# A change to a kernel

A Trainium2 kernel in Tile for eight cores. Each change is traced through the code before it is run; then its result is given, and at the end why.

## The inputs

From the reference program:

~~~python
kernel_name = 'mk_vit_tower_postln_d1_tok_img768_r4_ef3a3f'
~~~

The reference program's inputs, by name, type and shape, before any split over the cores:

~~~text
x: bfloat16 [32, 3, 64, 64]
L0_tok_W: bfloat16 [192, 768]
L0_tok_b: bfloat16 [192]
L0_attn_in_proj_w: bfloat16 [4, 768, 192]
L0_attn_conv_w: bfloat16 [4, 384, 4]
L0_attn_conv_b: bfloat16 [4, 384]
L0_attn_x_proj_w: bfloat16 [4, 44, 384]
L0_attn_dt_proj_w: bfloat16 [4, 384, 12]
L0_attn_dt_proj_b: bfloat16 [4, 384]
L0_attn_A_log: bfloat16 [4, 384, 16]
L0_attn_D_param: bfloat16 [4, 384]
L0_attn_out_proj_w: bfloat16 [4, 192, 384]
L0_attn_ln_g: bfloat16 [4, 192]
L0_attn_ln_b: bfloat16 [4, 192]
L0_ffn_Wr: bfloat16 [8, 192]
L0_ffn_Wi: bfloat16 [8, 768, 192]
L0_ffn_bi: bfloat16 [8, 768]
L0_ffn_Wo: bfloat16 [8, 192, 768]
L0_ffn_bo: bfloat16 [8, 192]
~~~

## The kernel

This version passes the check below. Parts that the changes do not touch are left out, as marked.

~~~python
import struct
import concourse.bass as bass
import concourse.tile as tile
from concourse import mybir
BF = mybir.dt.bfloat16
F32 = mybir.dt.float32
ACT = mybir.ActivationFunctionType
ALU = mybir.AluOpType
PSUM = bass.MemoryType.PSUM
L = 4
DM = 192
DI = 384
NST = 16
R = 12
NTOK = 64
NH = 2
TT = NTOK // NH
NS = TT // 16
GROUPS = [list(range(8))]
def input_shard_spec():
    ax = ("core_a", "core_b", "hbm")
    return {
        "x": (ax, None, None, None),
        "L0_ffn_Wi": (ax, None, None),
        "L0_ffn_bi": (ax, None),
        "L0_ffn_Wo": (ax, None, None),
    }
def kernel(tc, ins, outs):
    nc = tc.nc
    V, S, G, T = nc.vector, nc.scalar, nc.gpsimd, nc.tensor
# ... lines 31 to 34 left out
    with ExitStack() as ctx:
        const = ctx.enter_context(tc.tile_pool(name="const", bufs=1))
        xr = const.tile([12, 4096], BF, name="xr")
        tokw = const.tile([96, 2, 768], BF, name="tokw")
        inw = const.tile([128, 6, DM], BF, name="inw")
        convw = const.tile([128, L, 3, 4], BF, name="convw")
        xpw = const.tile([44, L, DI], BF, name="xpw")
        dtw = const.tile([128, L, 3, R], BF, name="dtw")
        dtb = const.tile([128, L, 3], BF, name="dtb")
        cb = const.tile([128, L, 3], BF, name="cb")
        alog = const.tile([128, L, 3, NST], BF, name="alog")
        dpar = const.tile([128, L, 3], BF, name="dpar")
        lng = const.tile([96, L, 2], BF, name="lng")
        lnb = const.tile([96, L, 2], BF, name="lnb")
        rows = const.tile([1, DM], BF, name="rows")
        my_in = const.tile([128, 3, DM], BF, name="my_in")
        my_out = const.tile([96, 2, DI], BF, name="my_out")
        my_outh = const.tile([96, DI], BF, name="my_outh")
        wi = const.tile([128, 6, DM], BF, name="wi")
        wo = const.tile([96, 2, 768], BF, name="wo")
        wr = const.tile([8, DM], BF, name="wr")
        bo = const.tile([8, DM], BF, name="bo")
        wiT = const.tile([128, 2, 768], BF, name="wiT")
        def ld(out, in_, q=nc.sync):
            q.dma_start(out=out, in_=in_)
# ... lines 60 to 84 left out
        EN = mybir.EngineType
        ctx.enter_context(tc.manual_schedule(engines={EN.PE, EN.Activation, EN.DVE, EN.Pool}))
        S.preload_act_table_set("natural_log_exp_and_others")
        hsend = [const.tile([97, 2, TT], BF, name=f"hsend{h}") for h in range(NH)]
        hall = [const.tile([128, 8, 2, TT], BF, name=f"hall{h}") for h in range(NH)]
        identf = const.tile([128, 128], F32, name="identf")
        ident = const.tile([128, 128], BF, name="ident")
        G.memset(identf[:], 0.0)
        G.affine_select(out=identf[:], in_=identf[:], compare_op=ALU.not_equal, fill=1.0, base=0,
                        pattern=[[-1, 128]], channel_multiplier=1)
        V.tensor_copy(ident[:], identf[:])
        ones = const.tile([1, NTOK], BF, name="ones")
        V.memset(ones[:], 1.0)
        nmean = const.tile([96, 96], BF, name="nmean")
        V.memset(nmean[:], -1.0 / DM)
        ones97 = const.tile([97, 96], BF, name="ones97")
        V.memset(ones97[:], 1.0)
        onesf = const.tile([96, 96], F32, name="onesf")
        V.memset(onesf[:], 1.0)
        eps = const.tile([128, 1], F32, name="eps")
# ... lines 105 to 107 left out
        xpad, dA, dblS, sqt = [], [], [], []
        for h in range(NH):
            xp_ = const.tile([128, 3, NS, 19], BF, name=f"xpad{h}")
            V.memset(xp_[:], 0.0)
            xpad.append(xp_)
            da_ = const.tile([128, 3, NST, NS, 16], F32, name=f"dA{h}")
            G.memset(da_[:, :, :, :, 0], 0.0)
            dA.append(da_)
            dblS.append(const.tile([32, TT], BF, name=f"dblS{h}"))
            sq_ = const.tile([97, 2, TT], BF, name=f"sqt{h}")
# ... lines 118 to 123 left out
        tokT = const.tile([128, 6, DM], BF, name="tokT")
        pT = const.tile([128, 2, 4, 3, 16], BF, name="pT")
        inwT = const.tile([96, 2, 768], BF, name="inwT")
        xpwT = const.tile([128, L, 3, 32], BF, name="xpwT")
        dtwT = const.tile([44, L, 3, 128], BF, name="dtwT")
        wcT = const.tile([128, L, 3, DI], BF, name="wcT")
        cdbT = const.tile([3, L, 2, 128], BF, name="cdbT")
        diag = const.tile([128, L, 3, 128, 5], BF, name="diag")
        identE = const.tile([128, 128, 5], BF, name="identE")
        cw5 = const.tile([128, L, 3, 5], BF, name="cw5")
        eA = const.tile([128, L, 3, NST], F32, name="eA")
        woT = const.tile([128, 6, DM], BF, name="woT")
        wrT = const.tile([96, 2, 8], F32, name="wrT")
        wshi = const.tile([96, 2 * DI], BF, name="wshi")
        walli = const.tile([96, 8, 2 * DI], BF, name="walli")
        wsho = const.tile([128, 3, 96], BF, name="wsho")
        wallo = const.tile([128, 8, 3, 96], BF, name="wallo")
        x0f = const.tile([96, 2, NTOK], F32, name="x0f")
        xT0 = const.tile([96, 2, NTOK], BF, name="xT0")
        hv = const.tile([96, 2, NTOK], F32, name="hv")
        hTf = const.tile([96, 2, NTOK], F32, name="hTf")
        work = ctx.enter_context(tc.tile_pool(name="work", bufs=2))
        big = ctx.enter_context(tc.tile_pool(name="big", bufs=1))
        with ExitStack() as mctx:
            psX = mctx.enter_context(tc.tile_pool(name="psX", bufs=1, space=PSUM))
            psB = mctx.enter_context(tc.tile_pool(name="psB", bufs=2, space=PSUM))
            pm_, py_, zo_ = [], [], []
            for h in range(NH):
                pm_.append(psX.tile([128, 512], F32, name=f"pm{h}"))
                py_.append(psX.tile([128, 512], F32, name=f"py{h}"))
                zo_.append(psX.tile([128, 512], F32, name=f"zo{h}"))
            tt = lambda e, o, a, b, op: e.tensor_tensor(out=o, in0=a, in1=b, op=op)
            sel = const.tile([32, NST], BF, name="sel")
            sel2 = const.tile([32, 2, 128], BF, name="sel2")
            selc = const.tile([32, 2], F32, name="selc")
            xr2 = const.tile([12, 4, 4, 256], BF, name="xr2")
            pp = psB.tile([128, 2, 16, 12], BF, name="B", tag="B")
            for hy in range(4):
                (S.copy if hy == 1 else V.tensor_copy)(xr2[:, hy].rearrange("p w (y x) -> p w y x", y=16), xr[:, hy * 1024:(hy + 1) * 1024].rearrange("p (y w x) -> p w y x", y=16, w=4))
            for hy in (0, 2, 1, 3):
                for wx in range(4):
                    for yh in range(2):
                        T.transpose(pp[:, yh, hy * 4 + wx, :], xr2[:, hy, wx, yh * 128:(yh + 1) * 128], ident[0:12, 0:12])
            V.tensor_copy(pT[:].rearrange("p h b c t -> p h t (b c)"), pp[:])
            V.tensor_copy(identE[:], ident[:].unsqueeze(2).to_broadcast([128, 128, 5]))
            for k in range(6):
                cc, yh = k // 2, k % 2
                if k % 3 == 0:
                    tw = (py_[1] if k else zo_[1])[:, 0:288].bitcast(BF).rearrange("p (k d) -> p k d", k=3)
                for e in range(2):
                    src = tokw[:, e, :].rearrange("p (y x c) -> p c y x", y=16, x=16)[:, cc, yh * 8:(yh + 1) * 8, :]
                    T.transpose(tw[:, k % 3, e * 96:(e + 1) * 96], src, ident[0:96, 0:96])
                if k == 2:
                    S.copy(tokT[:, 0:3, :], tw)
                if k == 5:
                    V.tensor_copy(tokT[:, 3:6, :], tw)
            blkI = const.tile([3, 3, TT], BF, name="blkI")
            V.tensor_copy(blkI[:], ident[0:3, 0:3].unsqueeze(2).to_broadcast([3, 3, TT]))
            def prep_sel():
                V.tensor_tensor(out=sel[:], in0=ident[0:32, 0:16], in1=ident[0:32, 16:32], op=ALU.add)
                V.reduce_sum(selc[:, 0:1], identf[0:32, 0:16], axis=mybir.AxisListType.X)
                V.reduce_sum(selc[:, 1:2], identf[0:32, 16:32], axis=mybir.AxisListType.X)
                V.tensor_copy(sel2[:], selc[:].unsqueeze(2).to_broadcast([32, 2, 128]))
            def embed():
                t = psB.tile([96, 2, NTOK], F32, name="B", tag="B")
                for c in range(2):
                    for k in range(6):
                        T.matmul(t[:, c, :], lhsT=tokT[:, k, c * 96:(c + 1) * 96], rhs=pT[:, k % 2, :, k // 2, :], start=k == 0, stop=False)
                    T.matmul(t[:, c, :], lhsT=rows[:, c * 96:(c + 1) * 96], rhs=ones[:], start=False, stop=True)
                S.copy(xT0[:], t[:])
                return t
            def prep_in0(s):
                bank = (py_[0], pm_[1])[s]
                t = bank[0:96, 0:384].bitcast(BF).rearrange("p (c e) -> p c e", c=2)
                for c in range(2):
                    for e in range(3):
                        T.transpose(t[:, c, e * 128:(e + 1) * 128], inw[:, s * 3 + e, c * 96:(c + 1) * 96], ident[:])
                return lambda: V.tensor_copy(inwT[:, :, s * DI:(s + 1) * DI], t)
            def prep_cw():
                G.tensor_copy(cw5[:, :, :, 0:4], convw[:])
                G.tensor_copy(cw5[:, :, :, 4], dpar[:])
            def prep_bi():
                G.memset(wiT[96:128], 0.0)
                ld(wiT[96:97, 0, :].rearrange("o (f p) -> o f p", f=6), ins["L0_ffn_bi"].rearrange("o (p f) -> o f p", p=128))
            def prep_diag(l, c, e):
                tt(e, diag[:, l, c], identE[:], cw5[:, l, c, :].unsqueeze(1).to_broadcast([128, 128, 5]), ALU.mult)
            def prep_cdb(l):
                t = (psB.tile([128, 512], F32, name="B", tag="B") if l else zo_[0])[0:3, 0:128].bitcast(BF).rearrange("p (j d) -> p j d", j=2)
                T.transpose(t[:, 0, :], cb[:, l, :], ident[:])
                T.transpose(t[:, 1, :], dtb[:, l, :], ident[:])
                return lambda: S.copy(cdbT[:, l], t)
            def prep_xp():
                t = psB.tile([128, L * 3, 32], BF, name="B", tag="B")
                for l in range(L):
                    for c in range(3):
                        T.transpose(t[:, l * 3 + c, :], xpw[0:32, l, :].rearrange("e (p c) -> e c p", c=3)[:, c, :], ident[0:32, 0:32])
                return lambda: V.tensor_copy(xpwT[:].rearrange("p l c e -> p (l c) e"), t[:])
            def prep_dt(l0, l1):
                t = py_[l0 // 2][:, 0:384].bitcast(BF).rearrange("p (l c d) -> p l c d", l=2, c=3) if l0 else psB.tile([64, 2, 3, 128], BF, name="B", tag="B")
                for l in range(l0, l1):
                    for c in range(3):
                        T.transpose(t[32:44, l - l0, c, :], dtw[:, l, c, :], ident[:])
                return lambda: V.tensor_copy(dtwT[32:44, l0:l1], t[32:44, 0:l1 - l0])
            def prep_wc(l, c, e):
                t = psB.tile([128, DI], F32, name="B", tag="B") if l else (py_[0], py_[1], zo_[1])[c][:, 0:DI]
                T.matmul(t[:], lhsT=xpw[32:44, l, :].rearrange("e (p c) -> e c p", c=3)[:, c, :], rhs=dtwT[32:44, l].rearrange("r e d -> r (e d)"), start=True, stop=True)
                if l == 0:
                    return t
                return lambda: S.copy(wcT[:, l, c, :], t[:])
            def prep_A():
                G.tensor_scalar(out=eA[:], in0=alog[:], scalar1=80.0, scalar2=None, op0=ALU.min)
            def prep_out(bank):
                ta = bank[:, 0:3 * 96].rearrange("p (c d) -> p c d", c=3)
                for c in range(3):
                    for o in range(2):
                        T.matmul(ta[:, c, :], lhsT=my_out[:, o, :].rearrange("e (p c) -> e c p", c=3)[:, c, :], rhs=nmean[:], start=c + o == 0, stop=False, skip_group_check=True)
                    T.matmul(ta[:, c, :], lhsT=my_outh[:].rearrange("e (p c) -> e c p", c=3)[:, c, :], rhs=ident[0:96, 0:96], start=False, stop=True, skip_group_check=True)
                return lambda: S.copy(wsho[:], ta)
            def prep_in_shard():
                t = zo_[1][0:96, 0:DI].bitcast(BF).rearrange("p (c e) -> p c e", c=2)
                for c in range(2):
                    for e in range(3):
                        T.transpose(t[:, c, e * 128:(e + 1) * 128], my_in[:, e, c * 96:(c + 1) * 96], ident[:])
                return lambda: S.copy(wshi[:].rearrange("p (c e) -> p c e", c=2), t)
            cx = ExitStack()
            ccs = {}
            def open_cc():
                ccs["cc"] = cx.enter_context(tc.collective(replica_groups=GROUPS, shared_outs=[walli[:], wallo[:]], sems=2))
            def send_in():
                cc = ccs["cc"]
                ccs["inc"] = cc.remote_dma_broadcast_einops(walli[:], wshi[:], remote_sem=cc.sems[0], repeat="R p f -> S p R f")
            def send_out():
                cc = ccs["cc"]
                ccs["inco"] = cc.remote_dma_broadcast_einops(wallo[:], wsho[:], remote_sem=cc.sems[1], repeat="R p c f -> S p R c f")
            def wait_in():
                ccs["cc"].wait_inc(ccs["cc"].sems[0], ccs["inc"], acquire=[walli[:]])
                cx.close()
            def wait_out():
                ccs["cc"].wait_inc(ccs["cc"].sems[1], ccs["inco"], acquire=[wallo[:]])
            def w_in(l, s, c, e):
                if l == 0:
                    return inwT[:, c, s * DI + e * 128:s * DI + (e + 1) * 128]
                return walli[0:96, 2 * l + s, c * DI + e * 128:c * DI + (e + 1) * 128]
            st = {}
            def layer(l, h):
                pm, py, zo = pm_[h], py_[h], zo_[h]
                seq = lambda a: a.rearrange("p e (s t) -> p e s t", s=NS)
                blk = lambda b, i: b[:, i * 3 * TT:(i + 1) * 3 * TT].rearrange("p (e t) -> p e t", e=3)
# ... lines 272 to 274 left out
                p_sy, p_sg = zo[0:96, 7 * TT:8 * TT], zo[0:96, 6 * TT:7 * TT]
                p_o = zo[0:96, 3 * TT:5 * TT].rearrange("p (c t) -> p c t", c=2)
                p_db = zo[0:32, 5 * TT:6 * TT]
                W = lambda shape, dt_, nm: (big if nm in ("E", "bc", "dtA", "dBu", "hs") else work).tile(shape, dt_, name=nm, tag=f"{nm}{h}")
                q = dict(st=st)
                sgx, sgz = W([128, 3, TT], F32, "sgx"), W([128, 3, TT], F32, "sgz")
                xc, zs, sz, yz, u = (W([128, 3, TT], BF, n) for n in ("xc", "zs", "sz", "yz", "u"))
                sa, sl, su, sm, sr, dt = (W([128, 3, TT], F32, n) for n in ("sa", "sl", "su", "sm", "sr", "dt"))
                E = W([32, NST, TT], BF, "E")
                bc = W([128, 2, NST, TT], BF, "bc")
                dtA = W([128, 3, NST, NS, 15], F32, "dtA")
                dBu, hs = W([128, 3, NST, TT], BF, "dBu"), W([128, 3, NST, TT], BF, "hs")
                X, Xb, Y = W([96, 2, TT], F32, "X"), W([96, 2, TT], BF, "Xb"), W([96, 2, TT], F32, "Y")
                pg, rs, ln, d = W([96, 2, TT], BF if l == L - 1 else F32, "pg"), W([96, TT], F32, "rs"), W([96, TT], F32, "ln"), W([96, 2, TT], BF, "d")
                st[l, h] = (Xb, Y, d)
                if l:
                    pXb, pY, pd = st[l - 1, h]
                pb = {}
                E40 = 2.3538526683702e17
                gb = lambda a: a[:, l, :].unsqueeze(2).to_broadcast([96, 2, TT])
                def proj(s, dst, x, first, last):
                    for c in range(2):
                        for e in range(3):
                            T.matmul(dst[:, e, :], lhsT=w_in(l, s, c, e), rhs=x[:, c, :], start=first and c + e == 0, stop=last and c == 1, skip_group_check=True)
                def initx(e):
                    proj(0, p_xi, pXb if l else xT0[:, :, h * TT:(h + 1) * TT], True, l == 0)
                    for j in range(2):
                        T.matmul(pm[:, (1 + j) * 3 * TT:(2 + j) * 3 * TT], lhsT=cdbT[:, l, j, :], rhs=blkI[:].rearrange("k e t -> k (e t)"), start=False, stop=False, skip_group_check=True)
                def conv(e):
                    for c in range(3):
                        for k in range(4):
                            T.matmul(seq(p_cv)[:, c], lhsT=diag[:, l, c, :, k], rhs=xpad[h][:, c, :, k:k + 16], start=False, stop=k == 3, skip_group_check=True)
                def wdt(eng):
                    for c in range(3):
                        for e in range(3):
                            T.matmul(p_dt[:, e, :], lhsT=wcT[:, l, c, e * 128:(e + 1) * 128], rhs=xc[:, c, :], start=False, stop=c == 2, skip_group_check=True)
                def xproj(e):
                    for c in range(3):
                        T.matmul(p_db, lhsT=xpwT[:, l, c, :], rhs=xc[:, c, :], start=False, stop=c == 2, skip_group_check=True)
                def expand(j):
                    pb[j] = psB.tile([128, NST, TT], F32, name="B", tag="B")
                    T.matmul(pb[j][:], lhsT=sel2[:, j, :], rhs=E[:], start=True, stop=True)
                def mk_dtA(c, n0, n1, e):
                    tt(e, dtA[:, c, n0:n1], seq(dt[:])[:, c, :, 1:16].unsqueeze(1).to_broadcast([128, n1 - n0, NS, 15]),
                       eA[:, l, c, n0:n1].unsqueeze(2).unsqueeze(3).to_broadcast([128, n1 - n0, NS, 15]), ALU.mult)
                def mk_dA(c, n0, n1):
                    act(dA[h][:, c, n0:n1, :, 1:16], dtA[:, c, n0:n1], ACT.Exp, scale=-1.0)
                def scan(c, n0, n1):
                    V.tensor_tensor_scan(out=hs[:, c, n0:n1].rearrange("p n t -> p (n t)"),
                                         data0=dA[h][:, c, n0:n1].rearrange("p n s t -> p (n s t)"),
                                         data1=dBu[:, c, n0:n1].rearrange("p n t -> p (n t)"),
                                         initial=0.0, op0=ALU.mult, op1=ALU.add)
                def skip_D(e):
                    for c in range(3):
                        T.matmul(p_y[:, c, :], lhsT=diag[:, l, c, :, 4], rhs=xc[:, c, :], start=c == 0, stop=False, skip_group_check=True)
                def ysum(c, n0, n1):
                    for n in range(n0, n1):
                        T.matmul(p_y[:, c, :], lhsT=ident[:], rhs=dBu[:, c, n, :], start=False, stop=n == NST - 1, skip_group_check=True)
                def oproj(c0, c1):
                    for c in range(c0, c1):
                        for o in range(2):
                            T.matmul(p_o[:, o, :], lhsT=wallo[:, 2 * l + o, c, :], rhs=yz[:, c, :], start=False, stop=c == 2, skip_group_check=True)
                def ssum(e):
                    for c in range(2):
                        T.matmul(p_ss, lhsT=ones97[:], rhs=sqt[h][:, c, :], start=False, stop=c == 1, skip_group_check=True)
                def mk_X(e):
                    if l:
                        tt(e, X[:], pY[:], pd[:], ALU.add)
                    else:
                        tt(e, X[:], x0f[:, :, h * TT:(h + 1) * TT], gb(lnb), ALU.add)
                def mk_Y(e):
                    if l < L - 1:
                        tt(e, Y[:], X[:], lnb[:, l + 1, :].unsqueeze(2).to_broadcast([96, 2, TT]), ALU.add)
                    else:
                        tt(e, Y[:], X[:], x0f[:, :, h * TT:(h + 1) * TT], ALU.add)
                        for c in range(2):
                            T.matmul(p_sy, lhsT=onesf[:], rhs=Y[:, c, :], start=False, stop=c == 1, skip_group_check=True)
                def center():
                    V.scalar_tensor_tensor(out=Y[:], in0=p_sy.unsqueeze(1).to_broadcast([96, 2, TT]), scalar=-1.0 / DM, in1=Y[:], op0=ALU.mult, op1=ALU.add)
                def mk_pg(e):
                    tt(V, pg[:], p_o, gb(lng), ALU.mult)
                    if l == L - 1:
                        for c in range(2):
                            T.matmul(p_sg, lhsT=ones97[0:96], rhs=pg[:, c, :], start=False, stop=c == 1, skip_group_check=True)
                def mk_d(e):
                    tt(V, d[:], pg[:], rs[:].unsqueeze(1).to_broadcast([96, 2, TT]), ALU.mult)
                pc = W([96, 2, TT], F32, "pc") if l == L - 1 else None
                def fin0():
                    V.scalar_tensor_tensor(out=pc[:], in0=p_sg.unsqueeze(1).to_broadcast([96, 2, TT]), scalar=-1.0 / DM, in1=pg[:], op0=ALU.mult, op1=ALU.add)
                    tt(V, pc[:], pc[:], rs[:].unsqueeze(1).to_broadcast([96, 2, TT]), ALU.mult)
                    tt(V, hv[:, :, h * TT:(h + 1) * TT], pc[:], Y[:], ALU.add)
                hq = W([96, 2, TT], BF, "hq") if l == L - 1 else None
                p_sq = py[0:96, 4 * TT:5 * TT]
                def fin1():
                    act(hq[:], hv[:, :, h * TT:(h + 1) * TT], ACT.Square)
                def fin2():
                    for c in range(2):
                        T.matmul(p_sq, lhsT=ones97[0:96], rhs=hq[:, c, :], start=c == 0, stop=c == 1)
                def fin3():
                    act(ln[:], p_sq, ACT.Ln, scale=1.0 / DM, bias=eps[0:96])
                    act(rs[:], ln[:], ACT.Exp, scale=-0.5)
                def fin4():
                    rb = rs[:].unsqueeze(1).to_broadcast([96, 2, TT])
                    tt(V, hsend[h][0:96], hv[:, :, h * TT:(h + 1) * TT], rb, ALU.mult)
                    tt(V, hTf[:, :, h * TT:(h + 1) * TT], hv[:, :, h * TT:(h + 1) * TT], rb, ALU.mult)
                stt = V.scalar_tensor_tensor
                half = {"": (0, NST), "a": (0, NST // 2), "b": (NST // 2, NST)}
                f = {
# ... lines 383 to 393 left out
                    "Xb": lambda e: e.tensor_copy(Xb[:], X[:]) if l < L - 1 else None,
                    "Y": mk_Y,
                    "zd": lambda e: proj(1, p_z, pd, False, True) if l else None,
                    "reluz": lambda e: act(sgz[:], p_z, ACT.Relu, bias=1.0, scale=0.025),
                    "expz": lambda e: act(sgz[:], sgz[:], ACT.Exp, scale=-40.0),
                    "lnz": lambda e: act(sgz[:], sgz[:], ACT.Ln, bias=1.0, scale=E40),
                    "exp2z": lambda e: act(sgz[:], sgz[:], ACT.Exp, scale=-1.0),
                    "zs": lambda e: S.copy(zs[:], p_z),
                    "sz": lambda e: tt(e, sz[:], zs[:], sgz[:], ALU.mult),
                    "wdt": wdt,
                    "xproj": xproj,
                    "dblS": lambda e: S.copy(dblS[h][:], p_db),
                    "E": lambda e: tt(e, E[:], dblS[h][:].unsqueeze(1).to_broadcast([32, NST, TT]), sel[:].unsqueeze(2).to_broadcast([32, NST, TT]), ALU.mult),
                    "Abs": lambda e: act(sa[:], p_dt, ACT.Abs),
                    "expd": lambda e: act(sa[:], sa[:], ACT.Exp, scale=-1.0),
                    "su": lambda e: V.tensor_scalar(out=su[:], in0=sa[:], scalar1=1.0, scalar2=1.0, op0=ALU.add, op1=ALU.subtract),
                    "sm": lambda e: stt(out=sm[:], in0=p_dt, scalar=0.0, in1=sa[:], op0=ALU.max, op1=ALU.add),
                    "lnd": lambda e: act(sl[:], sa[:], ACT.Ln, bias=1.0),
                    "sr": lambda e: tt(e, sr[:], sm[:], su[:], ALU.subtract),
                    "dt": lambda e: tt(e, dt[:], sl[:], sr[:], ALU.add),
                    "exB": lambda e: expand(0),
                    "bcB": lambda e: S.copy(bc[:, 0], pb[0][:]),
                    "exC": lambda e: expand(1),
                    "bcC": lambda e: S.copy(bc[:, 1], pb[1][:]),
                    "u": lambda e: tt(e, u[:], dt[:], xc[:], ALU.mult),
                    "skipD": skip_D,
                    "yz01": lambda e: tt(V, yz[:, 0:2], p_y[:, 0:2], sz[:, 0:2], ALU.mult),
                    "yz2": lambda e: tt(V, yz[:, 2], p_y[:, 2], sz[:, 2], ALU.mult),
                    "o01": lambda e: oproj(0, 2),
                    "o2": lambda e: oproj(2, 3),
                    "sq": lambda e: act(sqt[h][0:96], p_o, ACT.Square),
                    "pg": mk_pg,
                    "ss": ssum,
                    "ln": lambda e: act(ln[:], p_ss, ACT.Ln, scale=1.0 / DM),
                    "rs": lambda e: act(rs[:], ln[:], ACT.Exp, scale=-0.5),
                    "d": mk_d,
# ... lines 430 to 440 left out
                return f
            def prep_wi(c, bank):
                t = bank[0:96, 0:DI].bitcast(BF)
                for f in range(6):
                    T.transpose(t[:, f * 128:(f + 1) * 128], wi[:, f, c * 96:(c + 1) * 96], ident[:])
                return lambda: S.copy(wiT[0:96, c, :], t)
            def prep_wo(g, n, bank):
                t = bank[:, 0:n * 96].bitcast(BF).rearrange("p (f d) -> p f d", f=n)
                for f in range(n):
                    for o in range(2):
                        T.transpose(t[:, f, o * 96:(o + 1) * 96], wo[:, o, :].rearrange("e (p f) -> e f p", f=6)[:, g + f, :], ident[0:96, 0:96])
                return lambda: V.tensor_copy(woT[:, g:g + n, :], t) if g else S.copy(woT[:, g:g + n, :], t)
            def prep_wr(bank):
                t = bank[0:96, 496:504].bitcast(BF).rearrange("p (c e) -> p c e", c=2)
                for c in range(2):
                    T.transpose(t[:, c, :], wr[:, c * 96:(c + 1) * 96], ident[0:8, 0:8])
                return lambda: V.tensor_copy(wrT[:], t)
            psb = lambda: psB.tile([128, 512], F32, name="B", tag="B")
            ORDER = [
                ("initx", -0.46, T), ("projd", 0.00, T), ("xpad", 0.36, S), ("conv", 0.65, T),
                ("relux", 1.46, S), ("expx", 1.74, S), ("initz", 0.98, T), ("lnx", 2.05, S),
                ("exp2x", 2.37, S), ("zd", 1.14, T), ("xc", 2.70, V), ("xproj", 2.98, T),
                ("dblS", 3.28, S), ("wdt", 3.08, T), ("reluz", 3.36, S), ("E", 3.66, G),
                ("Abs", 3.55, S), ("expz", 3.68, S), ("expd", 3.86, S), ("lnd", 4.17, S),
                ("sm", 4.17, V), ("su", 4.34, V), ("sr", 4.59, V), ("lnz", 4.35, S),
                ("dt", 4.88, V), ("Xn", 4.91, G), ("exB", 4.76, T), ("bcB", 5.39, S),
                ("dtA0a", 5.21, G), ("dtA2", 5.29, V), ("u", 5.86, V), ("dtA0b", 5.75, G),
                ("skipD", 5.57, T), ("exC", 6.25, T), ("exp2", 5.98, S), ("dtA1", 6.49, G),
                ("dBu1", 7.43, G), ("zs", 6.56, S), ("exp0a", 6.82, S), ("dBu2", 6.26, V),
                ("exp0b", 7.12, S), ("dBu0", 6.60, V), ("scan2b", 7.06, V), ("scan0", 7.65, V),
                ("exp1", 7.67, S), ("bcC", 8.17, S), ("hC2b", 8.81, G), ("scan1", 8.76, V),
                ("exp2z", 9.73, S), ("y2b", 9.51, T), ("hC0", 9.41, G), ("sz", 10.52, G),
                ("hC1", 10.05, V), ("y1", 10.54, T), ("scan2a", 10.38, V), ("y0", 11.08, T),
                ("Y", 11.84, G), ("hC2a", 11.09, V), ("y2a", 11.62, T), ("yz01", 12.23, V),
                ("yz2", 12.37, V), ("o01", 12.49, T), ("o2", 12.65, T), ("sq", 13.05, S),
                ("ss", 13.33, T), ("pg", 13.31, V), ("Xb", 13.47, G), ("ln", 13.66, S),
                ("rs", 13.89, S), ("d", 14.15, V),
            ]
            P = 7.18
            ff = [const.tile([128, 6, 8 * TT], BF, name=f"ff{h}") for h in range(NH)]
            part = [const.tile([96, 2, 8 * TT], BF, name=f"part{h}") for h in range(NH)]
            got = [const.tile([96, 8, 2, TT], BF, name=f"got{h}") for h in range(NH)]
            banks = [[(b, o) for b in (pm_[0], py_[0], zo_[0]) for o in (0, 256)],
                     [(py_[1], 0), (pm_[1], 0), (pm_[0], 0), (py_[0], 0), (zo_[0], 0), (py_[1], 256)]]
            def mm1(h, f):
                b, o = banks[h][f]
                for c in range(2):
                    T.matmul(b[:, o:o + 256].rearrange("p (r t) -> p r t", r=8), lhsT=wiT[:, c, f * 128:(f + 1) * 128], rhs=hall[h][:, :, c, :], start=c == 0, stop=c == 1)
            def gelu(h, f):
                b, o = banks[h][f]
                act(ff[h][:, f, :], b[:, o:o + 256], ACT.Gelu)
            def mm2(h, f):
                for o in range(2):
                    first = f == 0 and (o == 0 or h == 1)
                    T.matmul(pn[h][o], lhsT=woT[:, f, o * 96:(o + 1) * 96], rhs=ff[h][:, f, :], start=first, stop=f == 5, skip_group_check=True)
            fx = ExitStack()
            def send_h(h):
                if h == 0:
                    ccs["h"] = fx.enter_context(tc.collective(replica_groups=GROUPS, shared_outs=[a[0:97] for a in hall], sems=2))
                cc = ccs["h"]
                ccs["h", h] = cc.remote_dma_broadcast_einops(hall[h][0:97], hsend[h][:], remote_sem=cc.sems[h], repeat="R p c t -> S p R c t")
            def wait_h(h):
                ccs["h"].wait_inc(ccs["h"].sems[h], ccs["h", h], acquire=[hall[h][0:97]])
                if h:
                    fx.close()
            wps = []
            def warm(n):
                if not wps:
                    wps.append(psB.tile([128, 512], F32, name="B", tag="B"))
                for _ in range(n):
                    T.matmul(wps[0][:, 0:128], lhsT=ident[:], rhs=wcT[:, 0, 0, 0:128], start=True, stop=True)
            wc0, ev = [], {}
            prog = [
                (3.305, lambda: ev.update(d1=prep_dt(1, 2))),
                (3.9, lambda: ev["d1"]()),
                (P + 1.45, lambda: ev.update(d2=prep_dt(2, 4))),
                (8.77, lambda: ev["d2"]()),
                (2.712, lambda: prep_diag(2, 1, V)),
                (2.713, lambda: prep_diag(2, 2, V)),
                (P + 1.6, lambda: ev.update(cdb1=prep_cdb(1))),
                (P + 2.72, lambda: ev["cdb1"]()),
                (2 * P + 3.25, lambda: ev.update(cdb2=prep_cdb(2))),
                (2 * P + 4.54, lambda: ev["cdb2"]()),
                (4 * P + 3.25, lambda: ev.update(cdb3=prep_cdb(3))),
                (4 * P + 4.54, lambda: ev["cdb3"]()),
                (7 * P + 12.66, lambda: warm(3)),
                (7 * P + 14.16, lambda: send_h(0)),
                (7 * P + 14.161, lambda: wait_h(0)),
# ... lines 529 to 531 left out
                (-2.1, open_cc),
                (-2.0, prep_cw),
                (-0.75, prep_bi),
                (P + 8.77, lambda: prep_diag(2, 0, V)),
                (3.31, lambda: ev.update(o1=prep_out(py_[1]))),
                (4.5, lambda: ev["o1"]()),
                (5.0, send_out),
                (5.6, lambda: ev.update(sh=prep_in_shard())),
                (7.55, lambda: ev["sh"]()),
                (8.9, send_in),
                (-1.95, lambda: prep_diag(0, 0, V)),
                (-1.94, lambda: prep_diag(0, 1, V)),
                (-1.97, lambda: [prep_diag(1, c, G) for c in range(2)]),
                (-1.985, lambda: prep_in0(0)()),
                (-1.8, lambda: prep_diag(0, 2, V)),
                (-1.5, lambda: ev.update(x0=embed())),
                (-1.2, lambda: prep_cdb(0)()),
                (-1.1, lambda: prep_dt(0, 1)()),
                (-1.0, lambda: V.tensor_copy(x0f[:], ev["x0"][:])),
                (-0.9, prep_sel),
                (-0.8, prep_A),
                (-0.79, lambda: prep_diag(1, 2, G)),
                (0.64, lambda: wc0.append(prep_wc(0, 0, None))),
                (0.66, lambda: wc0.extend(prep_wc(0, c, None) for c in (1, 2))),
                (0.67, lambda: ev.update(xp=prep_xp())),
                (0.68, lambda: V.tensor_copy(wcT[:, 0, 0, :], wc0[0])),
                (0.69, lambda: V.tensor_copy(wcT[:, 0, 1, :], wc0[1])),
                (4 * P + 8.77, lambda: prep_diag(3, 0, V)),
                (3 * P + 8.77, lambda: prep_diag(3, 2, V)),
                (0.7, lambda: ev["xp"]()),
                (0.672, lambda: ev.update(in1=prep_in0(1))),
                (2.38, lambda: S.copy(wcT[:, 0, 2, :], wc0[2])),
                (0.705, lambda: ev["in1"]()),
                (0.5, lambda: act(eA[:], eA[:], ACT.Exp)),
                (2 * P + 8.77, lambda: prep_diag(3, 1, V)),
                (13.1, wait_in),
                (12.3, wait_out),
            ]
            for i, (k, t0, t1) in enumerate([(k + j, *t) for k in (1, 3, 5) for j, t in ((0, (1.5, 2.71)), (0, (3.2, 4.53)), (1, (1.5, 2.71)))]):
                prog.append((k * P + t0, lambda i=i: ev.update({i: prep_wc(1 + i // 3, i % 3, S)})))
                prog.append((k * P + t1, lambda i=i: ev[i]()))
            for t0, t1, k, g in [(6.9, 8.66, "wi0", lambda: prep_wi(0, pm_[0])), (8.66, 9.9, "wi1", lambda: prep_wi(1, psb())),
                                 (9.6, 10.0, "wo0", lambda: prep_wo(0, 4, psb())), (12.66, 13.34, "wo1", lambda: prep_wo(4, 2, pm_[0])),
                                 (12.67, 13.35, "wr", lambda: prep_wr(pm_[0]))]:
                prog.append((7 * P + t0, lambda k=k, g=g: ev.update({k: g()})))
                prog.append((7 * P + t1, lambda k=k: ev[k]()))
            for l in range(L):
                for h in range(NH):
                    f = layer(l, h)
                    for n, t, e in ORDER:
                        if l == 0 and n == "initx":
                            t = -0.05
                        if l == 0 and n == "initz":
                            t = max(t, 3.29 if h == 0 else 0.0)
                        if l == 0 and h == 0 and n in ("zd", "reluz", "expz", "lnz"):
                            t += 0.7
                        if l == L - 1 and n == "ss":
                            t = 13.30
                        if l == L - 1 and n == "pg":
                            prog.append((7 * P + 12.375 if h == 0 else 7 * P + t + 0.001, f["center"]))
                        if l == L - 1 and n == "d":
                            for k, dt in enumerate((12.38, 12.6, 13.335, 13.9, 14.151)):
                                prog.append((7 * P + (dt if h == 0 else t + 0.01 * k), f["fin"][k]))
                            continue
                        prog.append(((2 * l + h) * P + t, lambda g=f[n], e=e: g(e)))
            prog.sort(key=lambda e: e[0])
            for _, f in prog:
                f()
            send_h(1)
            wait_h(1)
            S.preload_act_table_set("gelu_and_others")
            pnA = psB.tile([96, 2, 8 * TT], F32, name="B", tag="B")
# ... lines 604 to 608 left out
            lg = const.tile([NTOK, 8], F32, name="lg")
            mx = const.tile([NTOK, 8], F32, name="mx")
            sm2 = const.tile([NTOK, 1], F32, name="sm2")
            ex = const.tile([NTOK, 8], F32, name="ex")
            wgt = const.tile([NTOK, 8], BF, name="wgt")
# ... lines 614 to 637 left out
            wT = const.tile([8, NTOK], BF, name="wT")
# ... lines 639 to 644 left out
            wb = const.tile([96, 8, NTOK], BF, name="wb")
# ... lines 646 to 653 left out
            prod = [const.tile([96, 8, 2, TT], BF, name=f"prod{h}") for h in range(NH)]
# ... lines 655 to 664 left out
            def layernorm(dst, src):
                st = work.tile([NTOK, 6], F32, name="st", tag="st")
                mv = work.tile([NTOK, 3], F32, name="mv", tag="mv")
                V.bn_stats(st[:], src)
                V.bn_aggr(mv[:, 0:2], st[:])
                act(mv[:, 2:3], mv[:, 1:2], ACT.Ln, bias=eps[0:NTOK])
                act(mv[:, 2:3], mv[:, 2:3], ACT.Exp, scale=-0.5)
                V.tensor_scalar(out=dst, in0=src, scalar1=mv[:, 0:1], scalar2=mv[:, 2:3], op0=ALU.subtract, op1=ALU.mult)
            res = const.tile([NTOK, DM], BF, name="res")
            layernorm(res[:], pf)
            every = const.tile([NTOK, 8, DM], BF, name="every")
# ... lines 676 to 681 left out
~~~

## The check

Each version is built for the chip and then run in the instruction-level simulator with its race detector on. The run must end, and the outputs must be finite and agree with the reference within bounds. A version can fail by a data race, a semaphore race, a deadlock, NaN or inf, wrong values, a read of memory that it has not written, or a refusal by the build. The simulator fills memory that was never written with NaN and refuses most reads of bytes that still belong to an earlier tile. Tile gives a tile its slot at its first write; tiles of one tag take their slots in the order in which the code first writes them, while other ready work may be reordered; a deadlock over slots is found when the kernel is built.

## Change 1, to the kernel above

~~~diff
--- before.py
+++ after.py
@@ -153,9 +153,6 @@
                 py_.append(psX.tile([128, 512], F32, name=f"py{h}"))
                 zo_.append(psX.tile([128, 512], F32, name=f"zo{h}"))
             tt = lambda e, o, a, b, op: e.tensor_tensor(out=o, in0=a, in1=b, op=op)
-            sel = const.tile([32, NST], BF, name="sel")
-            sel2 = const.tile([32, 2, 128], BF, name="sel2")
-            selc = const.tile([32, 2], F32, name="selc")
             xr2 = const.tile([12, 4, 4, 256], BF, name="xr2")
             pp = psB.tile([128, 2, 16, 12], BF, name="B", tag="B")
             for hy in range(4):
@@ -179,11 +176,6 @@
                     V.tensor_copy(tokT[:, 3:6, :], tw)
             blkI = const.tile([3, 3, TT], BF, name="blkI")
             V.tensor_copy(blkI[:], ident[0:3, 0:3].unsqueeze(2).to_broadcast([3, 3, TT]))
-            def prep_sel():
-                V.tensor_tensor(out=sel[:], in0=ident[0:32, 0:16], in1=ident[0:32, 16:32], op=ALU.add)
-                V.reduce_sum(selc[:, 0:1], identf[0:32, 0:16], axis=mybir.AxisListType.X)
-                V.reduce_sum(selc[:, 1:2], identf[0:32, 16:32], axis=mybir.AxisListType.X)
-                V.tensor_copy(sel2[:], selc[:].unsqueeze(2).to_broadcast([32, 2, 128]))
             def embed():
                 t = psB.tile([96, 2, NTOK], F32, name="B", tag="B")
                 for c in range(2):
@@ -203,12 +195,12 @@
                 G.tensor_copy(cw5[:, :, :, 0:4], convw[:])
                 G.tensor_copy(cw5[:, :, :, 4], dpar[:])
             def prep_bi():
-                G.memset(wiT[96:128], 0.0)
+                G.memset(wiT[96:128].bitcast(F32), 0.0)
                 ld(wiT[96:97, 0, :].rearrange("o (f p) -> o f p", f=6), ins["L0_ffn_bi"].rearrange("o (p f) -> o f p", p=128))
             def prep_diag(l, c, e):
                 tt(e, diag[:, l, c], identE[:], cw5[:, l, c, :].unsqueeze(1).to_broadcast([128, 128, 5]), ALU.mult)
-            def prep_cdb(l):
-                t = (psB.tile([128, 512], F32, name="B", tag="B") if l else zo_[0])[0:3, 0:128].bitcast(BF).rearrange("p (j d) -> p j d", j=2)
+            def prep_cdb(l, bank):
+                t = bank[0:3, DI:512].bitcast(BF).rearrange("p (j d) -> p j d", j=2)
                 T.transpose(t[:, 0, :], cb[:, l, :], ident[:])
                 T.transpose(t[:, 1, :], dtb[:, l, :], ident[:])
                 return lambda: S.copy(cdbT[:, l], t)
@@ -224,8 +216,10 @@
                     for c in range(3):
                         T.transpose(t[32:44, l - l0, c, :], dtw[:, l, c, :], ident[:])
                 return lambda: V.tensor_copy(dtwT[32:44, l0:l1], t[32:44, 0:l1 - l0])
-            def prep_wc(l, c, e):
-                t = psB.tile([128, DI], F32, name="B", tag="B") if l else (py_[0], py_[1], zo_[1])[c][:, 0:DI]
+            def prep_wc(l, c, bank=None):
+                if l == 0:
+                    bank = (py_[0], py_[1], zo_[1])[c]
+                t = (bank or psB.tile([128, 512], F32, name="B", tag="B"))[:, 0:DI]
                 T.matmul(t[:], lhsT=xpw[32:44, l, :].rearrange("e (p c) -> e c p", c=3)[:, c, :], rhs=dtwT[32:44, l].rearrange("r e d -> r (e d)"), start=True, stop=True)
                 if l == 0:
                     return t
@@ -275,12 +269,11 @@
                 p_sy, p_sg = zo[0:96, 7 * TT:8 * TT], zo[0:96, 6 * TT:7 * TT]
                 p_o = zo[0:96, 3 * TT:5 * TT].rearrange("p (c t) -> p c t", c=2)
                 p_db = zo[0:32, 5 * TT:6 * TT]
-                W = lambda shape, dt_, nm: (big if nm in ("E", "bc", "dtA", "dBu", "hs") else work).tile(shape, dt_, name=nm, tag=f"{nm}{h}")
+                W = lambda shape, dt_, nm: (big if nm in ("bc", "dtA", "dBu", "hs") else work).tile(shape, dt_, name=nm, tag=f"{nm}{h}")
                 q = dict(st=st)
                 sgx, sgz = W([128, 3, TT], F32, "sgx"), W([128, 3, TT], F32, "sgz")
                 xc, zs, sz, yz, u = (W([128, 3, TT], BF, n) for n in ("xc", "zs", "sz", "yz", "u"))
                 sa, sl, su, sm, sr, dt = (W([128, 3, TT], F32, n) for n in ("sa", "sl", "su", "sm", "sr", "dt"))
-                E = W([32, NST, TT], BF, "E")
                 bc = W([128, 2, NST, TT], BF, "bc")
                 dtA = W([128, 3, NST, NS, 15], F32, "dtA")
                 dBu, hs = W([128, 3, NST, TT], BF, "dBu"), W([128, 3, NST, TT], BF, "hs")
@@ -311,9 +304,11 @@
                 def xproj(e):
                     for c in range(3):
                         T.matmul(p_db, lhsT=xpwT[:, l, c, :], rhs=xc[:, c, :], start=False, stop=c == 2, skip_group_check=True)
-                def expand(j):
-                    pb[j] = psB.tile([128, NST, TT], F32, name="B", tag="B")
-                    T.matmul(pb[j][:], lhsT=sel2[:, j, :], rhs=E[:], start=True, stop=True)
+                def expand(j, n0, n1):
+                    if n0 == 0:
+                        pb[j] = psB.tile([128, NST, TT], F32, name="B", tag="B")
+                    for n in range(n0, n1):
+                        T.matmul(pb[j][:, n, :], lhsT=ident[0:32, j * NST + n:j * NST + n + 1].to_broadcast([32, 128]), rhs=dblS[h][:], start=True, stop=True)
                 def mk_dtA(c, n0, n1, e):
                     tt(e, dtA[:, c, n0:n1], seq(dt[:])[:, c, :, 1:16].unsqueeze(1).to_broadcast([128, n1 - n0, NS, 15]),
                        eA[:, l, c, n0:n1].unsqueeze(2).unsqueeze(3).to_broadcast([128, n1 - n0, NS, 15]), ALU.mult)
@@ -403,17 +398,18 @@
                     "wdt": wdt,
                     "xproj": xproj,
                     "dblS": lambda e: S.copy(dblS[h][:], p_db),
-                    "E": lambda e: tt(e, E[:], dblS[h][:].unsqueeze(1).to_broadcast([32, NST, TT]), sel[:].unsqueeze(2).to_broadcast([32, NST, TT]), ALU.mult),
                     "Abs": lambda e: act(sa[:], p_dt, ACT.Abs),
                     "expd": lambda e: act(sa[:], sa[:], ACT.Exp, scale=-1.0),
-                    "su": lambda e: V.tensor_scalar(out=su[:], in0=sa[:], scalar1=1.0, scalar2=1.0, op0=ALU.add, op1=ALU.subtract),
+                    "su": lambda e: e.tensor_scalar(out=su[:], in0=sa[:], scalar1=1.0, scalar2=1.0, op0=ALU.add, op1=ALU.subtract),
                     "sm": lambda e: stt(out=sm[:], in0=p_dt, scalar=0.0, in1=sa[:], op0=ALU.max, op1=ALU.add),
                     "lnd": lambda e: act(sl[:], sa[:], ACT.Ln, bias=1.0),
                     "sr": lambda e: tt(e, sr[:], sm[:], su[:], ALU.subtract),
                     "dt": lambda e: tt(e, dt[:], sl[:], sr[:], ALU.add),
-                    "exB": lambda e: expand(0),
+                    "exBa": lambda e: expand(0, 0, 8),
+                    "exBb": lambda e: expand(0, 8, 16),
                     "bcB": lambda e: S.copy(bc[:, 0], pb[0][:]),
-                    "exC": lambda e: expand(1),
+                    "exCa": lambda e: expand(1, 0, 8),
+                    "exCb": lambda e: expand(1, 8, 16),
                     "bcC": lambda e: S.copy(bc[:, 1], pb[1][:]),
                     "u": lambda e: tt(e, u[:], dt[:], xc[:], ALU.mult),
                     "skipD": skip_D,
@@ -460,20 +456,21 @@
                 ("initx", -0.46, T), ("projd", 0.00, T), ("xpad", 0.36, S), ("conv", 0.65, T),
                 ("relux", 1.46, S), ("expx", 1.74, S), ("initz", 0.98, T), ("lnx", 2.05, S),
                 ("exp2x", 2.37, S), ("zd", 1.14, T), ("xc", 2.70, V), ("xproj", 2.98, T),
-                ("dblS", 3.28, S), ("wdt", 3.08, T), ("reluz", 3.36, S), ("E", 3.66, G),
-                ("Abs", 3.55, S), ("expz", 3.68, S), ("expd", 3.86, S), ("lnd", 4.17, S),
-                ("sm", 4.17, V), ("su", 4.34, V), ("sr", 4.59, V), ("lnz", 4.35, S),
-                ("dt", 4.88, V), ("Xn", 4.91, G), ("exB", 4.76, T), ("bcB", 5.39, S),
-                ("dtA0a", 5.21, G), ("dtA2", 5.29, V), ("u", 5.86, V), ("dtA0b", 5.75, G),
-                ("skipD", 5.57, T), ("exC", 6.25, T), ("exp2", 5.98, S), ("dtA1", 6.49, G),
-                ("dBu1", 7.43, G), ("zs", 6.56, S), ("exp0a", 6.82, S), ("dBu2", 6.26, V),
-                ("exp0b", 7.12, S), ("dBu0", 6.60, V), ("scan2b", 7.06, V), ("scan0", 7.65, V),
-                ("exp1", 7.67, S), ("bcC", 8.17, S), ("hC2b", 8.81, G), ("scan1", 8.76, V),
-                ("exp2z", 9.73, S), ("y2b", 9.51, T), ("hC0", 9.41, G), ("sz", 10.52, G),
-                ("hC1", 10.05, V), ("y1", 10.54, T), ("scan2a", 10.38, V), ("y0", 11.08, T),
-                ("Y", 11.84, G), ("hC2a", 11.09, V), ("y2a", 11.62, T), ("yz01", 12.23, V),
-                ("yz2", 12.37, V), ("o01", 12.49, T), ("o2", 12.65, T), ("sq", 13.05, S),
-                ("ss", 13.33, T), ("pg", 13.31, V), ("Xb", 13.47, G), ("ln", 13.66, S),
+                ("dblS", 3.28, S), ("wdt", 3.08, T), ("exBa", 3.30, T), ("reluz", 3.36, S),
+                ("Xn", 3.50, G), ("Xb", 3.55, G), ("Y", 3.60, G), ("Abs", 3.55, S),
+                ("expz", 3.68, S), ("expd", 3.86, S), ("lnd", 4.17, S), ("sm", 4.17, V),
+                ("su", 4.20, G), ("lnz", 4.35, S), ("sr", 4.59, G), ("exBb", 4.76, T),
+                ("dt", 4.88, V), ("u", 5.25, V), ("dtA0a", 5.21, G), ("bcB", 5.39, S),
+                ("skipD", 5.57, T), ("exCa", 5.60, T), ("dtA0b", 5.75, G), ("exp0a", 5.98, S),
+                ("dBu0", 6.00, V), ("exCb", 6.25, T), ("dtA2b", 6.30, G), ("scan0a", 6.50, V),
+                ("dtA1", 6.60, G), ("zs", 6.75, S), ("exp0b", 6.82, S), ("dBu2", 7.00, V),
+                ("exp2b", 7.10, S), ("dtA2a", 7.20, G), ("scan0b", 7.30, V), ("scan2b", 7.65, V),
+                ("exp1", 7.67, S), ("bcC", 8.17, S), ("dBu1", 8.20, V), ("scan1", 8.76, V),
+                ("hC0", 8.81, G), ("hC2b", 9.41, G), ("y0", 9.51, T), ("exp2a", 9.57, S),
+                ("exp2z", 9.73, S), ("hC1", 10.05, V), ("scan2a", 10.38, V), ("y2b", 10.50, T),
+                ("sz", 10.52, G), ("y1", 10.54, T), ("hC2a", 11.09, V), ("y2a", 11.62, T),
+                ("yz01", 12.23, V), ("yz2", 12.37, V), ("o01", 12.49, T), ("o2", 12.65, T),
+                ("sq", 13.05, S), ("ss", 13.33, T), ("pg", 13.31, V), ("ln", 13.66, S),
                 ("rs", 13.89, S), ("d", 14.15, V),
             ]
             P = 7.18
@@ -517,12 +514,6 @@
                 (8.77, lambda: ev["d2"]()),
                 (2.712, lambda: prep_diag(2, 1, V)),
                 (2.713, lambda: prep_diag(2, 2, V)),
-                (P + 1.6, lambda: ev.update(cdb1=prep_cdb(1))),
-                (P + 2.72, lambda: ev["cdb1"]()),
-                (2 * P + 3.25, lambda: ev.update(cdb2=prep_cdb(2))),
-                (2 * P + 4.54, lambda: ev["cdb2"]()),
-                (4 * P + 3.25, lambda: ev.update(cdb3=prep_cdb(3))),
-                (4 * P + 4.54, lambda: ev["cdb3"]()),
                 (7 * P + 12.66, lambda: warm(3)),
                 (7 * P + 14.16, lambda: send_h(0)),
                 (7 * P + 14.161, lambda: wait_h(0)),
@@ -545,10 +536,9 @@
                 (-1.985, lambda: prep_in0(0)()),
                 (-1.8, lambda: prep_diag(0, 2, V)),
                 (-1.5, lambda: ev.update(x0=embed())),
-                (-1.2, lambda: prep_cdb(0)()),
+                (-1.2, lambda: prep_cdb(0, zo_[0])()),
                 (-1.1, lambda: prep_dt(0, 1)()),
                 (-1.0, lambda: V.tensor_copy(x0f[:], ev["x0"][:])),
-                (-0.9, prep_sel),
                 (-0.8, prep_A),
                 (-0.79, lambda: prep_diag(1, 2, G)),
                 (0.64, lambda: wc0.append(prep_wc(0, 0, None))),
@@ -559,17 +549,21 @@
                 (4 * P + 8.77, lambda: prep_diag(3, 0, V)),
                 (3 * P + 8.77, lambda: prep_diag(3, 2, V)),
                 (0.7, lambda: ev["xp"]()),
-                (0.672, lambda: ev.update(in1=prep_in0(1))),
+                (0.71, lambda: ev.update(in1=prep_in0(1))),
                 (2.38, lambda: S.copy(wcT[:, 0, 2, :], wc0[2])),
-                (0.705, lambda: ev["in1"]()),
+                (2.706, lambda: ev["in1"]()),
                 (0.5, lambda: act(eA[:], eA[:], ACT.Exp)),
                 (2 * P + 8.77, lambda: prep_diag(3, 1, V)),
                 (13.1, wait_in),
                 (12.3, wait_out),
             ]
-            for i, (k, t0, t1) in enumerate([(k + j, *t) for k in (1, 3, 5) for j, t in ((0, (1.5, 2.71)), (0, (3.2, 4.53)), (1, (1.5, 2.71)))]):
-                prog.append((k * P + t0, lambda i=i: ev.update({i: prep_wc(1 + i // 3, i % 3, S)})))
-                prog.append((k * P + t1, lambda i=i: ev[i]()))
+            for l in range(1, L):
+                k = 2 * l - 1
+                for c, (s0, t1, b) in enumerate([(0, 2.71, None), (0, 2.72, py_[1]), (1, 2.71, None)]):
+                    prog.append(((k + s0) * P + 1.5 + 0.01 * c, lambda l=l, c=c, b=b: ev.update({(l, c): prep_wc(l, c, b)})))
+                    prog.append(((k + s0) * P + t1, lambda l=l, c=c: ev[l, c]()))
+                prog.append((k * P + 1.53, lambda l=l: ev.update({l: prep_cdb(l, py_[1])})))
+                prog.append((k * P + 4.53, lambda l=l: ev[l]()))
             for t0, t1, k, g in [(6.9, 8.66, "wi0", lambda: prep_wi(0, pm_[0])), (8.66, 9.9, "wi1", lambda: prep_wi(1, psb())),
                                  (9.6, 10.0, "wo0", lambda: prep_wo(0, 4, psb())), (12.66, 13.34, "wo1", lambda: prep_wo(4, 2, pm_[0])),
                                  (12.67, 13.35, "wr", lambda: prep_wr(pm_[0]))]:
@@ -585,6 +579,8 @@
                             t = max(t, 3.29 if h == 0 else 0.0)
                         if l == 0 and h == 0 and n in ("zd", "reluz", "expz", "lnz"):
                             t += 0.7
+                        if l == L - 1 and n == "Y":
+                            t = 11.84
                         if l == L - 1 and n == "ss":
                             t = 13.30
                         if l == L - 1 and n == "pg":
~~~

### Trace

1. Hunks in order.
   - `sel`, `sel2`, `selc` and `prep_sel` are removed.
   - `prep_bi` zeroes `wiT[96:128]` through an F32 view.
   - `prep_cdb(l, bank)` uses columns 384:512 of a given bank.
   - `prep_wc(l, c, bank=None)` may take a given bank instead of tag "B".
   - Tile `E` goes.
   - `expand(j, n0, n1)` does 8 small matmuls per call, 16 per `j`, from `dblS` with broadcast identity columns.
   - `su` takes its engine from the order list, now G.
   - `ORDER` is retimed: `Xn`, `Xb`, `Y` come early, and `scan0`, `exp2`, `dtA2` are split into halves.
   - The old `cdb1..3` entries go. `in1` moves to 0.71 and 2.706.
   - The `prep_wc` loop for layers 1 to 3 is rewritten, with c=1 and `prep_cdb` in `py_[1]`.
   - `Y` of the last layer stays at 11.84.

2. Does anything still use the removed names? `sel` served only `E`, and `sel2` served only the old `expand`; both are replaced. `E` is gone from `ORDER`. The printed lines hold no other user.

3. `wiT` is [128, 2, 768] BF, so the F32 view has 768 words per partition on partitions 96 to 127. It covers the same bytes, and G writes SBUF. The bias DMA still follows the memset in code.

4. Does the new `expand` give the same rows? For j=0, n=0, lhsT is column 0 of `ident[0:32]` repeated 128 times, so out[m, t] = dblS[0, t]. For j=0, n=8 it picks row 8; for j=1, n=15 it picks row 31. Rows 0:16 and 16:32 are B and C, as `sel2` separated them before. K is 32 on both sides and the output is 32 columns. Each matmul has `start=True`, which per the Trainium skill's PSUM page clears bits over the bank, not data. No group here accumulates, so earlier columns keep their values. `dblS` is written at 3.28 and first read at 3.30. Equivalent.

5. Tag "B" has two slots. In a half, pb[0] is taken at 3.30 and last read at 5.39; pb[1] is taken at 5.60 and read at 8.17. Before them `prep_wc` c=0 takes one at k*P+1.5 and is read at 2.71. Each reader is issued before its slot must be taken again: at P+1.5 = 8.68 the previous half's `bcC` at 8.17 has already been issued. No cycle shows here.

6. Retimed chain, producers against consumers: dtA0a 5.21, exp0a 5.98, scan0a 6.50 with dBu0 6.00 (u 5.25, bcB 5.39). dtA0b 5.75, exp0b 6.82, scan0b 7.30. dtA2b 6.30, exp2b 7.10, dBu2 7.00, scan2b 7.65. dtA1 6.60, exp1 7.67, dBu1 8.20, scan1 8.76. dtA2a 7.20, exp2a 9.57, scan2a 10.38. hC0 8.81 follows bcC 8.17, and y0 9.51 follows it. Every read has its writer earlier. Splitting the scan at n=8 is harmless, because `dA[..., 0]` is zero at each segment start. The bodies behind the half names lie in left-out lines.

7. `su` on G reads `sa` and writes `su`, both in SBUF, so G is allowed. `Xn` 3.50, `Xb` 3.55, `Y` 3.60 keep X before its readers. At the last layer `mk_Y` also runs `p_sy` matmuls, and its time is restored to 11.84.

8. `in1`: `prep_in0(1)` fills `pm_[1]` at 0.71 and is copied at 2.706. The first h=1 use of `pm_[1]` is `initx` at P-0.05 = 7.13. Closed.

9. Now `py_[1]` under the rewritten loop. For l=1, k=1. With (s0, t1, b) in turn:
   - c=0: 1*P+1.50 = 8.68, tag "B", copied at 9.89.
   - c=1: 1*P+1.51 = 8.69, bank `py_[1]`, columns 0:384, copied at 9.90.
   - c=2: 2*P+1.52 = 15.88, tag "B".
   - cdb: 1*P+1.53 = 8.71, `py_[1][0:3, 384:512]`, copied at 11.71.
   
   Who else holds `py_[1]` at that time? The unchanged entry `(P + 1.45, lambda: ev.update(d2=prep_dt(2, 4)))` runs at 8.63. In it `t = py_[l0 // 2][:, 0:384].bitcast(BF)` with l0=2 gives `py_[1]`, columns 0:384. Its copy is `(8.77, lambda: ev["d2"]())`.

10. Does the copy come before the overwrite? Sorted order is 8.63 transposes into `py_[1]`, 8.68 wc c=0, 8.69 wc c=1 into `py_[1][:, 0:384]` on all 128 partitions with `start=True`, 8.71 cdb, 8.77 `V.tensor_copy(dtwT[32:44, 2:4], t[32:44, 0:2])`. The overwrite comes first in code. Both writers are on T, which the TensorE page says completes matmuls in program order, and the copy follows the later write in program order too, so Tile makes it wait for that write. This is a sequenced read of the wrong data, not a race. All 2*3*128 = 768 BF values per partition sit in exactly the 384 words overwritten, so none of the transposed `dtw` for layers 2 and 3 survives.

11. Could the old code have had this? There, c=1 in the first half of the loop used tag "B", and cdb1 used tag "B" at P+1.6; neither touched `py_[1]`. The collision is new.

12. What does `dtwT[32:44, 2:4]` hold? It gets the 16-bit halves of fp32 words of `wc` for layer 1. The high halves are plausible small numbers. The low halves are the low 16 bits of an fp32 sum of 12 products, read as bf16: their exponent field is fp32 mantissa bits 14 to 7, nearly arbitrary. There are 12*384 = 4608 such halves; about one in 256 has exponent 255, some 18 NaN or inf values, and about half of the rest have huge magnitude.

13. Who reads it? `prep_wc(2, c, ...)` at 3P+1.5 uses `rhs=dtwT[32:44, 2]` and layer 3 likewise. The contraction over 12 rows spreads one NaN to a whole column of `wcT[:, 2]`, `wdt` adds it into `p_dt`, and dt, dA, u and the scan carry it onward, with huge values able to give inf - inf as well. `center` and the norm sums then mix channels, so outputs would be reached.

14. Among the other uses of `py_[1]`: layers 2 and 3 use it at 3P+1.51 and 5P+1.51 with copies by +2.72, and cdb is copied by +4.53, all before `skipD` at +5.57. `prep_out(py_[1])` at 3.31 is copied at 4.5. No second collision appears among the printed lines.

15. Weighing: the overwrite of the d2 transposes is certain on every schedule, since the order is fixed in code. No build check or race stands ahead of it. The bytes read as bf16 would almost surely include NaN or inf, so non-finite values are likelier than finite wrong ones. The forecast is failure through NaN or inf from layer 2 on.

Verdict before the run: it produces NaN or inf (chance of passing: 3 in 100).

### Result

The version produced NaN or inf.

~~~text
concourse.bass_interp.WorkerFailure: Worker process crashed during simulation: 4 (exit code 1), 5 (exit code 1), 8 (exit code 1)
Worker 4 raised bass_rust.NonfiniteError: py1_224 has 17 nan elements, 0.18446180555555555%
(The other workers' errors are in this exception's `raised`, and on stderr.)
~~~

## Trying a fix

Steps 9 to 12 found this. `py1_224` is `py_[1]`; 17 NaN at 0.18446% means 9216 elements, the 12 × 768 bf16 values that the `d2` copy reads at 8.77 after the 8.69 overwrite. That copy must precede 8.69; moving it alone keeps the new bank use.

~~~diff
--- before.py
+++ after.py
@@ -512,5 +512,5 @@
                 (3.9, lambda: ev["d1"]()),
                 (P + 1.45, lambda: ev.update(d2=prep_dt(2, 4))),
-                (8.77, lambda: ev["d2"]()),
+                (8.64, lambda: ev["d2"]()),
                 (2.712, lambda: prep_diag(2, 1, V)),
                 (2.713, lambda: prep_diag(2, 2, V)),
~~~

At 8.64 the copy follows the transposes at 8.63 and precedes the `prep_wc` matmul at 8.69, which Tile makes wait for that read. No tile or slot is added, and every wait still points to earlier code, so no cycle arises. The main risk is a second fault hidden by the NaN, in the retimed scan halves or the small `expand` matmuls, whose callers partly lie in left-out lines; the printed chains look consistent, so a pass is likely. Chance of passing: 88 in 100.

The patched version passed the check.

The run confirms that copying at 8.64 cures the overwrite: the copy now reads the transposes before the 8.69 product. The patched version was not run on a chip. All of the change stays, but V now takes the copy before `scan1` at 8.76 rather than after it. "That copy must precede 8.69" holds only while the writers stay put: issuing the c=1 product after 8.77 is another place to mend. `prep_cdb(1)` may stay, since it writes only columns 384:512 and the copy reads columns 0:384.

## Why change 1 failed

The deciding rule comes from the code: bytes held in a bank must be copied before the next writer of those bytes in program order. Tile orders a late copy after that writer, so no race is reported and the wrong bytes are read. In the passing kernel the c=1 product used tag "B", so `py_[1]` kept the transposes.

On a chip (not run) the same overwrite would happen: the Trainium skill's TensorE page says matmuls complete in program order, so layers 2 and 3 would get wrong weights. The harm is real.

The trace in hindsight. The trace's forecast was right, by the true cause: steps 9 and 10 found the overwrite between 8.63 and 8.77. Step 12's estimate of "some 18 NaN or inf values" was a statistical guess, and it came close to the count reported.

One step is false. Step 15: "The forecast is failure through NaN or inf from layer 2 on" is wrong in its last four words. The stop is at the copy at 8.77, in layer 0's second half. Step 13's spread through `wcT` was therefore never reached.

Step 6 rested partly on left-out lines, as it said. Step 14's clearing of the other bank uses was limited to the printed lines, as it also said. The pass of the patched version showed no second fault behind the first, in the retimed chains or in the other uses of the bank.

To carry over. When a change gives scratch work a fixed PSUM bank in place of a pool tag, list every scheduled entry that writes or copies that bank, resolving computed indices such as `py_[l0 // 2]`, and check that no writer of the same bytes falls between another's write and its copy. A writer of other columns may, as long as it does not clear the written bits of a group in the bank that is still accumulating, as `prep_cdb(1)` at 8.71 does between the c=1 product and its copy.
